# A change to a kernel

A Trainium2 kernel in Tile for eight cores. Each change is traced through the code before it is run; then its result is given, and at the end why.

## The inputs

From the reference program:

~~~python
kernel_name = 'mk_macaron_d1_jaxref_r4_9fc58e'
_drawn_inputs = setup_float32
def setup_float32(seed: int=0):
    np.random.seed(seed)
    _w = jnp.asarray
    def _L0_attn_setup():
        import math
        import jax, jax.numpy as jnp
        import numpy as np
        N_HEAD = 16
        X_INT = -100.0
        Y_INT = 1.0
        POWER = 2
        DIVISOR = 1000.0
        def polymax(x):
            m = Y_INT / X_INT
            lin_cond = (x >= X_INT) & (x <= 0)
            x_lin = jnp.where(lin_cond, x, 0.0)
            lin = jnp.where(lin_cond, m * x_lin + Y_INT, 0.0)
            pos_cond = x > 0
            x_pos = jnp.where(pos_cond, x, 0.0)
            poly = jnp.where(pos_cond, x_pos ** POWER + Y_INT, 0.0)
            return (poly + lin) / DIVISOR
        key = jax.random.key(0)
        k1, k2, k3 = jax.random.split(key, 3)
        B, T, C = (2, 512, 256)
        x = jax.random.normal(k1, (B, T, C), dtype=jnp.float32)
        W_attn = jax.random.normal(k2, (C, 3 * C), dtype=jnp.float32) * (1.0 / math.sqrt(C))
        W_proj = jax.random.normal(k3, (C, C), dtype=jnp.float32) * (1.0 / math.sqrt(C))
        return {'x': x, 'W_attn': W_attn, 'W_proj': W_proj}
    _L0_attn_in = _L0_attn_setup()
    def _L0_ffn_setup():
        import jax, jax.numpy as jnp
        import numpy as np
        key = jax.random.key(0)
        k1, k2, k3, k4, k5 = jax.random.split(key, 5)
        d_in, d_out, r = (256, 256, 32)
        x = jax.random.normal(k1, (8, 2048, d_in), dtype=jnp.float32)
        W = jax.random.normal(k2, (d_out, d_in), dtype=jnp.float32) * (1.0 / np.sqrt(d_in))
        b = jax.random.normal(k3, (d_out,), dtype=jnp.float32) * 0.01
        V_r = jax.random.normal(k4, (d_in, r), dtype=jnp.float32) * (1.0 / np.sqrt(d_in))
        C = jax.random.normal(k5, (d_out, r), dtype=jnp.float32) * (1.0 / np.sqrt(r))
        return {'x': x, 'W': W, 'b': b, 'V_r': V_r, 'C': C}
    _L0_ffn_in = _L0_ffn_setup()
    _d = {'L0_attn_x': _L0_attn_in['x'], 'L0_attn_W_attn': _L0_attn_in['W_attn'], 'L0_attn_W_proj': _L0_attn_in['W_proj'], 'L0_ffn_W': _L0_ffn_in['W'], 'L0_ffn_b': _L0_ffn_in['b'], 'L0_ffn_V_r': _L0_ffn_in['V_r'], 'L0_ffn_C': _L0_ffn_in['C']}
    _x0 = _d['L0_attn_x']
    _d['L0_attn_x'] = jax.random.normal(jax.random.fold_in(jax.random.key(0), 1), (4, 2048, 256), dtype=_x0.dtype)
    del _x0
    return _d
def setup_float32(seed=0):
    import zlib
    import numpy as np
    out = dict(_drawn_inputs(seed))
    spreads = {}
    factors = {'L0_ffn_b': 6.456}
    for name, (base, spread) in spreads.items():
        noise = np.random.default_rng([zlib.crc32(name.encode()), seed]).standard_normal(out[name].shape)
        drawn = base * np.exp(spread * noise) if base else spread * noise
        out[name] = jnp.asarray(drawn.astype(out[name].dtype))
    for name, factor in factors.items():
        out[name] = (out[name] * factor).astype(out[name].dtype)
    return out
def setup_inputs():
    return {k: jnp.asarray(v).astype(jnp.bfloat16) for k, v in setup_float32(0).items()}
~~~

## The kernel

This version passes the check below.

~~~python
import concourse.bass as bass
from concourse import mybir
BF = mybir.dt.bfloat16
F32 = mybir.dt.float32
ALU = mybir.AluOpType
AF = mybir.ActivationFunctionType
ET = mybir.EngineType
P = 128
H = 64
NCH = 8
EPS = 1e-5
GROUPS = [list(range(8))]
QS = 25.0
def input_shard_spec():
    return {"L0_attn_x": (("core_a", "core_b"), None, None)}
def kernel(tc, ins, outs):
    nc = tc.nc
    with tc.sbuf_pool(name="const", bufs=1) as cp:
        bufs = dict(
            ev=[cp.tile([P, 8, 512], BF, name=f"ev{g}") for g in range(4)],
            every=[cp.tile([P, 8, 256], BF, name=f"every{c}") for c in range(NCH)],
        )
        with tc.collective(replica_groups=GROUPS, sems=12,
                           shared_outs=[t[:] for t in bufs["ev"] + bufs["every"]]) as cc:
            body(tc, nc, ins, outs, cp, bufs, cc)
def body(tc, nc, ins, outs, cp, bufs, cc):
    x_in = ins["L0_attn_x"]
    w_attn = ins["L0_attn_W_attn"]
    w_proj = ins["L0_attn_W_proj"]
    w_ffn = ins["L0_ffn_W"]
    b_ffn = ins["L0_ffn_b"]
    v_r = ins["L0_ffn_V_r"]
    c_r = ins["L0_ffn_C"]
    out = outs[0]
    w_sb = cp.tile([P, 2, 256], BF, name="w_sb")
    nc.scalar.dma_start(out=w_sb[:], in_=w_ffn[:, :].rearrange("(a p) d -> p a d", p=P))
    vr_sb = cp.tile([P, 2, 32], BF, name="vr_sb")
    nc.scalar.dma_start(out=vr_sb[:], in_=v_r[:, :].rearrange("(a p) r -> p a r", p=P))
    pid = nc.sync.partition_id()
    half = pid % 2
    peer = nc.s_assert_within(pid + 1 - 2 * half, 0, 7)
    xv = x_in[:, :, :].rearrange("b (c four p) d -> (b four) p c d", four=4, p=H)
    x_own = cp.tile([P, NCH, 256], BF, name="x_own")
    for s in (slice(0, 2), slice(2, 4), slice(4, 8)):
        nc.sync.dma_start(out=x_own[0:H, s, :], in_=xv[bass.ds(half, 1), :, s, :].rearrange("o p c d -> (o p) c d"))
        nc.sync.dma_start(out=x_own[H:P, s, :], in_=xv[bass.ds(3 - half, 1), :, s, :].rearrange("o p c d -> (o p) c d"))
    c_sb = cp.tile([P, 2, 32], BF, name="c_sb")
    nc.scalar.dma_start(out=c_sb[:], in_=c_r[:, :].rearrange("(a p) r -> p a r", p=P))
    b_sb = cp.tile([1, 256], BF, name="b_sb")
    nc.scalar.dma_start(out=b_sb[:], in_=b_ffn[:].rearrange("(o d) -> o d", o=1))
    nc.scalar.preload_act_table_set("sqrt_and_others")
    wkv = cp.tile([P, 2, 512], BF, name="wkv")
    nc.sync.dma_start(out=wkv[:], in_=w_attn[:, 256:768].rearrange("(a p) d -> p a d", p=P))
    wq_raw = cp.tile([P, 2, 256], BF, name="wq_raw")
    nc.sync.dma_start(out=wq_raw[:], in_=w_attn[:, 0:256].rearrange("(a p) d -> p a d", p=P))
    ident = cp.tile([P, P], BF, name="ident")
    ones_row = cp.tile([1, P], BF, name="ones_row")
    eps_t = cp.tile([P, 1], F32, name="eps_t")
    gtab = cp.tile([P, 2], F32, name="gtab")
    gate = cp.tile([P, 1], F32, name="gate")
    wp = cp.tile([P, 4, 256], BF, name="wp")
    wq = cp.tile([P, 2, 4, P], BF, name="wq")
    wk = cp.tile([P, 2, 4, P], BF, name="wk")
    aug = cp.tile([P, 4], F32, name="aug")
    aug1 = cp.tile([P, 1], F32, name="aug1")
    bdm = cp.tile([P, 4], F32, name="bdm")
    mlo = cp.tile([P, 1], F32, name="mlo")
    mhi = cp.tile([P, 1], F32, name="mhi")
    glo = cp.tile([P, 1], F32, name="glo")
    ghi = cp.tile([P, 1], F32, name="ghi")
    cmask = cp.tile([P, 2, 4, H], F32, name="cmask")
    nmask = cp.tile([P, 2, 4, H], F32, name="nmask")
    kT = cp.tile([P, 4, 16, P], BF, name="kT")
    qT = cp.tile([P, 4, NCH, P], BF, name="qT")
    kn = cp.tile([P, 4, 16, 32], BF, name="kn")
    vn = cp.tile([P, 16, 256], BF, name="vn")
    x1o = cp.tile([P, NCH, 256], BF, name="x1o")
    sbd = cp.tile([P, NCH, 2, 4, 4, 32], BF, name="sbd")
    U = cp.tile([P, 16, 4, 16], F32, name="U")
    weff = cp.tile([P, 2, 256], BF, name="weff")
    bh = cp.tile([1, 256], BF, name="bh")
    xT1 = [cp.tile([P, 2, 256], BF, name=f"xh2T{g}") for g in range(4)]
    XT = [cp.tile([P, 2, 2, 2, P], BF, name=f"XT{g}") for g in range(4)]
    load = {"act": 0.0, "dve": 0.0, "pool": 0.0}
    with tc.manual_schedule(engines={ET.PE, ET.Activation, ET.DVE, ET.Pool, ET.SP}):
        nc.gpsimd.memset(ident[:].bitcast(F32), 0.0)
        nc.gpsimd.affine_select(out=ident[:], in_=ident[:], pattern=[[-1, P]], compare_op=ALU.not_equal,
                                fill=1.0, base=0, channel_multiplier=1)
        nc.vector.memset(gtab[:, 0:1], 0.0)
        nc.vector.memset(gtab[:, 1:2], 1.0)
        nc.sync.dma_start(out=gate[:], in_=gtab[:, bass.ds(half, 1)])
        nc.vector.memset(eps_t[:], EPS)
        nc.vector.memset(ones_row[:], 1.0)
        nc.vector.memset(mlo[:], 0.0)
        nc.vector.memset(mlo[0:H, :], 1.0)
        nc.vector.memset(wp[:].bitcast(F32), 0.0)
        for hh in range(4):
            nc.sync.dma_start(
                out=wp[32 * hh : 32 * hh + 16, :, :],
                in_=w_proj[:, :].rearrange("(hg hh e) d -> hh e hg d", hg=4, hh=4)[hh],
            )
        nc.vector.memset(wq[:].bitcast(F32), 0.0)
        nc.vector.memset(wk[:].bitcast(F32), 0.0)
        nc.vector.memset(U[:, 0], 0.0)
        def consts_pool():
            nc.gpsimd.memset(aug[:], 0.0)
            nc.gpsimd.affine_select(out=aug[:], in_=aug[:], pattern=[[-32, 4]], compare_op=ALU.not_equal,
                                    fill=1.0, base=-16, channel_multiplier=1)
            nc.gpsimd.memset(bdm[:], -1.0)
            nc.gpsimd.affine_select(out=bdm[:], in_=bdm[:], pattern=[[-32, 4]], compare_op=ALU.is_ge,
                                    fill=0.0, base=0, channel_multiplier=1)
            nc.gpsimd.affine_select(out=bdm[:], in_=bdm[:], pattern=[[32, 4]], compare_op=ALU.is_ge,
                                    fill=0.0, base=31, channel_multiplier=-1)
            for a in range(2):
                nc.gpsimd.tensor_scalar(
                    out=wk[:, a].rearrange("p g (h r) -> p g h r", r=32)[:, :, :, 0:16],
                    in0=wkv[:, a, 0:256].rearrange("p (g h r) -> p g h r", g=4, h=4),
                    scalar1=1.0, scalar2=0.0, op0=ALU.mult, op1=ALU.add)
                nc.gpsimd.tensor_scalar(
                    out=wq[:, a].rearrange("p g (h r) -> p g h r", r=32)[:, :, :, 0:16],
                    in0=wq_raw[:, a].rearrange("p (g h r) -> p g h r", g=4, h=4),
                    scalar1=QS, scalar2=0.0, op0=ALU.mult, op1=ALU.add)
        def consts_pool2():
            nc.gpsimd.memset(kn[:].bitcast(F32)[:, :, :, 8:16], 0.0)
            nc.gpsimd.memset(kn[:, :, :, 16:17], 1.0)
            nc.gpsimd.memset(cmask[:], 1.0)
            nc.gpsimd.affine_select(out=cmask[0:H, 0], in_=cmask[0:H, 0], pattern=[[0, 4], [1, H]], compare_op=ALU.is_ge,
                                    fill=0.0, base=0, channel_multiplier=-1)
            nc.gpsimd.affine_select(out=cmask[:, 1], in_=cmask[:, 1], pattern=[[0, 4], [1, H]], compare_op=ALU.is_ge,
                                    fill=0.0, base=H, channel_multiplier=-1)
            nc.gpsimd.memset(sbd[:].bitcast(F32).rearrange("p c w g h r -> p (c w g h) r")[:, :, 8:16], 0.0)
        def rstd_a(pool, mv, n, tag):
            sd = pool.tile([P, n, 1], F32, name=f"sd_{tag}", tag=f"sd_{tag}")
            nc.scalar.activation(sd[:], mv[:, :, 1:2], AF.Sqrt, bias=eps_t[:])
            return sd
        def rstd_b(pool, mv, sd, n, tag):
            rs = pool.tile([P, n, 1], F32, name=f"rs_{tag}", tag=f"rs_{tag}")
            nc.vector.reciprocal(rs[:], sd[:])
            nm = pool.tile([P, n, 1], F32, name=f"nm_{tag}", tag=f"nm_{tag}")
            nc.vector.scalar_tensor_tensor(out=nm[:], in0=mv[:, :, 0:1], scalar=-1.0, in1=rs[:],
                                           op0=ALU.mult, op1=ALU.mult)
            return rs, nm
        kmap = [0, 1, 2, 3]
        def proj_steps(g, psum):
            steps = []
            def kv_step(u, w):
                b = 4 * g + 2 * u + w
                st = {}
                def pe():
                    st["p"] = ps = psum()
                    for k in range(2):
                        nc.tensor.matmul(ps[:], XT[g][:, k, u, w, :], wkv[:, k, :], start=(k == 0), stop=(k == 1))
                def ev():
                    ps = st["p"]
                    kd, ks = kn[:, 2 * u + w, :, 0:16], ps[:, 0:256].rearrange("p (h r) -> p h r", h=16)
                    if load["act"] + 0.53 < load["dve"] + 0.66:
                        nc.scalar.copy(kd, ks)
                        nc.scalar.copy(vn[:, b, :], ps[:, 256:512])
                        load["act"] += 0.53
                    else:
                        nc.vector.tensor_copy(out=kd, in_=ks)
                        nc.vector.tensor_copy(out=vn[:, b, :], in_=ps[:, 256:512])
                        load["dve"] += 0.66
                return pe, ev
            def k_step(hg):
                st = {}
                def pe():
                    st["p"] = ps = psum()
                    for k in range(2):
                        nc.tensor.matmul(ps[:], wk[:, k, hg, :], XT[g][:, k].rearrange("p c w i -> p (c w i)"),
                                         start=(k == 0), stop=(k == 1))
                def ev():
                    dst = kT[:, hg, 4 * g : 4 * g + 4, :].rearrange("p b i -> p (b i)")
                    if load["act"] + 0.478 < load["dve"] + 0.598:
                        nc.scalar.copy(dst, st["p"][:])
                        load["act"] += 0.478
                    else:
                        nc.vector.tensor_copy(out=dst, in_=st["p"][:])
                        load["dve"] += 0.598
                return pe, ev
            def q_step(hp):
                st = {}
                def pe():
                    st["p"] = ps = psum()
                    for u in range(2):
                        for k in range(2):
                            nc.tensor.matmul(ps[:, 256 * u : 256 * u + 256], wq[:, k, 2 * hp + u, :], xT1[g][:, k, :],
                                             start=(k == 0), stop=(k == 1), skip_group_check=True)
                def ev():
                    qd = qT[:, 2 * hp : 2 * hp + 2, 2 * g : 2 * g + 2, :].rearrange("p u c i -> p u (c i)")
                    qs = st["p"][:].rearrange("p (u i) -> p u i", u=2)
                    if load["act"] + 0.57 < load["dve"] + 0.6:
                        nc.scalar.activation(qd, qs, AF.Identity, bias=aug1[:])
                        load["act"] += 0.57
                    else:
                        nc.vector.tensor_scalar(out=qd, in0=qs, scalar1=aug1[:], scalar2=None, op0=ALU.add)
                        load["dve"] += 0.6
                return pe, ev
            def state_step(u):
                c = 2 * g + u
                st = {}
                def pe():
                    st["p"] = ps = psum()
                    for w in range(2 if c < NCH - 1 else 1):
                        for hg in range(4):
                            for hh in range(4):
                                h = 4 * hg + hh
                                o = w * 64 + hg * 16
                                nc.tensor.matmul(ps[32 * hh : 32 * hh + 32, o : o + 16], kn[:, 2 * u + w, h, :],
                                                 vn[:, 2 * c + w, 16 * h : 16 * h + 16], start=True, stop=True,
                                                 skip_group_check=True)
                def ev():
                    sp = st["p"][:, 0:128].rearrange("p (w g r) -> p w g r", w=2, g=4)
                    for w in range(2 if c < NCH - 1 else 1):
                        b = 2 * c + w
                        nc.vector.tensor_tensor(out=U[:, b + 1], in0=sp[:, w], in1=U[:, b], op=ALU.add)
                    nc.gpsimd.tensor_tensor(
                        sbd[:, c].rearrange("p w g h r -> p (w g) h r")[:, :, :, 0:16],
                        U[:, 2 * c : 2 * c + 2].rearrange("p w g r -> p (w g) r").unsqueeze(2).to_broadcast([P, 8, 4, 16]),
                        bdm[:].unsqueeze(1).unsqueeze(3).to_broadcast([P, 8, 4, 16]), ALU.mult)
                    load["dve"] += 0.27
                    load["pool"] += 1.0
                return pe, ev
            for u in range(2):
                for w in range(2):
                    steps.append(kv_step(u, w))
            steps += [k_step(hg) for hg in range(4)]
            steps += [q_step(0), q_step(1), state_step(0), state_step(1)]
            return steps
        with tc.sbuf_pool(name="small", bufs=2) as small:
            with tc.sbuf_pool(name="p1", bufs=4) as wp1, tc.psum_pool(name="ps1", bufs=2) as ps1:
                T = [dict() for _ in range(NCH)]
                mv1 = {}
                sd1 = {}
                rn1 = {}
                def weights():
                    nc.scalar.mul(bh[:], b_sb[:], 0.5)
                    rt = ps1.tile([P, 512], BF, name="rt", tag="T")
                    vrT = cp.tile([32, 512], BF, name="vrT")
                    for a in range(2):
                        nc.tensor.transpose(rt[0:32, a * P : a * P + P], vr_sb[:, a, :], ident[:])
                        nc.tensor.transpose(rt[0:32, 256 + a * P : 256 + a * P + P], c_sb[:, a, :], ident[:])
                    nc.scalar.copy(vrT[:], rt[0:32, :])
                    for k in range(2):
                        wps = ps1.tile([P, 256], F32, name="wps", tag="X", bufs=3)
                        for ob in range(2):
                            nc.tensor.matmul(wps[:, ob * P : ob * P + P], w_sb[:, ob, k * P : k * P + P], ident[:],
                                             start=(ob == 0), stop=False, skip_group_check=True)
                        nc.tensor.matmul(wps[:], vrT[:, k * P : k * P + P], vrT[:, 256:512], start=False, stop=True,
                                         skip_group_check=True)
                        nc.scalar.mul(weff[:, k, :], wps[:], 0.5)
                def bn1(t):
                    g = t // 2
                    if t % 2 == 0:
                        mv1[g] = wp1.tile([P, 2, 2], F32, name="mv1")
                    st = wp1.tile([P, 6], F32, name="st")
                    nc.vector.bn_stats(st[:], x_own[:, t, :])
                    nc.vector.bn_aggr(mv1[g][:, t % 2, :], st[:])
                    if t % 2 == 1:
                        sd1[g] = rstd_a(wp1, mv1[g], 2, "a")
                def rn(g):
                    rn1[g] = rstd_b(wp1, mv1[g], sd1[g], 2, "a")
                def xh(t):
                    g = t // 2
                    rs, nm = rn1[g]
                    T[t]["xh"] = x = wp1.tile([P, 256], BF, name="xh", bufs=8)
                    nc.gpsimd.tensor_scalar(out=x[:], in0=x_own[:, t, :], scalar1=rs[:, t % 2], scalar2=nm[:, t % 2],
                                            op0=ALU.mult, op1=ALU.add)
                def peA(t):
                    T[t]["X"] = X = ps1.tile([P, 256], F32, name="X", tag="X", bufs=3)
                    nc.tensor.matmul(X[:], ident[:], x_own[:, t, :], start=True, stop=False, skip_group_check=True)
                    nc.tensor.matmul(X[:], ones_row[:], bh[:], start=False, stop=False, skip_group_check=True)
                    Tt = ps1.tile([P, 2, P], BF, name="Tt", tag="T")
                    for k in range(2):
                        nc.tensor.transpose(Tt[:, k, :], T[t]["xh"][:, k * P : k * P + P], ident[:])
                    T[t]["xT"] = xT = wp1.tile([P, 2, P], BF, name="xT")
                    nc.scalar.copy(xT[:], Tt[:])
                def peB(t):
                    X, xT = T[t]["X"], T[t]["xT"]
                    for k in range(2):
                        nc.tensor.matmul(X[:], xT[:, k, :], weff[:, k, :], start=False, stop=(k == 1), skip_group_check=True)
                    nc.scalar.copy(x1o[:, t, :], X[:])
                def bn2(t):
                    st = wp1.tile([P, 6], F32, name="st2")
                    nc.vector.bn_stats(st[:], x1o[:, t, :])
                    T[t]["mv"] = mv = wp1.tile([P, 1, 2], F32, name="mv2")
                    nc.vector.bn_aggr(mv[:, 0, :], st[:])
                    T[t]["sd"] = rstd_a(wp1, mv, 1, "b")
                def xh2(t):
                    rs, nm = rstd_b(wp1, T[t]["mv"], T[t]["sd"], 1, "b")
                    T[t]["xh2"] = x = wp1.tile([P, 256], BF, name="xh2")
                    nc.vector.tensor_scalar(out=x[:], in0=x1o[:, t, :], scalar1=rs[:, 0], scalar2=nm[:, 0],
                                            op0=ALU.mult, op1=ALU.add)
                def peC(t):
                    g = t // 2
                    Tt = ps1.tile([P, 2, P], BF, name="T2", tag="T")
                    for k in range(2):
                        nc.tensor.transpose(Tt[:, k, :], T[t]["xh2"][:, k * P : k * P + P], ident[:])
                    nc.scalar.copy(xT1[g][:, :, (t % 2) * P : (t % 2) * P + P], Tt[:])
                    if t % 2 == 1:
                        send(g)
                def place(g, src, who):
                    for w in range(2):
                        o = H * (w ^ who)
                        nc.sync.dma_start(
                            out=XT[g][:, :, :, w, o : o + H].rearrange("p k c i -> p (k c) i"),
                            in_=src.rearrange("p (kc w i) -> p kc w i", kc=4, w=2)[:, :, w, :])
                def send(g):
                    ev = bufs["ev"][g]
                    inc = cc.remote_dma_broadcast_einops(ev[:], xT1[g][:].rearrange("p k i -> p (k i)"),
                                                         remote_sem=cc.sems[g], repeat="R p f -> S p R f")
                    cc.wait_inc(cc.sems[g], inc, acquire=[ev[:]])
                    place(g, xT1[g][:].rearrange("p k i -> p (k i)"), 0)
                    place(g, ev[:, bass.ds(peer, 1), :].rearrange("p o f -> p (o f)"), 1)
                def ps_proj():
                    return ps1.tile([P, 512], F32, name="pq", tag="Q", bufs=3)
                wm = ps_proj()
                zero = wp1.tile([P, 512], BF, name="zero", bufs=1)
                nc.vector.memset(zero[:].bitcast(F32), 0.0)
                for _ in range(8):
                    nc.tensor.matmul(wm[:], zero[:, 0:P], zero[:], start=True, stop=True, skip_group_check=True)
                for t in range(4):
                    bn1(t)
                weights()
                rn(0)
                xh(0), xh(1)
                bn1(4), bn1(5)
                rn(1)
                xh(2), xh(3)
                bn1(6), bn1(7)
                rn(2), rn(3)
                for t in range(4, 8):
                    xh(t)
                consts_pool()
                stages = [(0, peA), (5, peC), (1, peB), (4, xh2), (2, bn2)]
                for k in range(NCH + 5):
                    for lag, fn in stages:
                        if 0 <= k - lag < NCH:
                            fn(k - lag)
                    if k == 6:
                        nc.vector.tensor_reduce(out=aug1[:], in_=aug[:], axis=mybir.AxisListType.X, op=ALU.max)
                        nc.vector.scalar_tensor_tensor(out=bdm[:], in0=aug[:], scalar=1.0001e4, in1=bdm[:],
                                                       op0=ALU.mult, op1=ALU.add)
                        nc.vector.tensor_scalar(out=bdm[:], in0=bdm[:], scalar1=1e4, scalar2=None, op0=ALU.min)
                consts_pool2()
                nc.vector.tensor_scalar(out=mhi[:], in0=mlo[:], scalar1=-1.0, scalar2=1.0, op0=ALU.mult, op1=ALU.add)
                nc.vector.scalar_tensor_tensor(out=glo[:], in0=mhi[:], scalar=gate[:], in1=mlo[:],
                                               op0=ALU.mult, op1=ALU.add)
                nc.vector.tensor_tensor(out=ghi[:], in0=mlo[:], in1=gate[:], op=ALU.mult)
                nc.vector.tensor_scalar(out=ghi[:], in0=ghi[:], scalar1=-1.0, scalar2=1.0, op0=ALU.mult, op1=ALU.add)
                nc.vector.tensor_scalar(out=cmask[:, 0], in0=cmask[:, 0], scalar1=glo[:], scalar2=None, op0=ALU.mult)
                nc.vector.tensor_scalar(out=cmask[:, 1], in0=cmask[:, 1], scalar1=ghi[:], scalar2=None, op0=ALU.mult)
                nc.vector.tensor_scalar(out=nmask[:], in0=cmask[:], scalar1=-1.0, scalar2=None, op0=ALU.mult)
                for g in range(1):
                    steps = proj_steps(g, ps_proj)
                    prev = None
                    for pe, ev in steps:
                        pe()
                        if prev:
                            prev()
                        prev = ev
                    prev()
            load.update(act=0.0, dve=0.0, pool=0.0)
            with tc.sbuf_pool(name="at", bufs=8) as at, tc.sbuf_pool(name="ep", bufs=3) as ep, \
                    tc.psum_pool(name="psA", bufs=3) as psA, \
                    tc.psum_pool(name="psY", bufs=1) as psY, tc.psum_pool(name="psG", bufs=1) as psG:
                slots = []
                for c in range(NCH):
                    mk = lambda kind, b, t: dict(c=c, kind=kind, b=b, t=t)
                    seq = []
                    F = list(range(4 * c // 2))
                    if not F:
                        seq += [[mk("dd", 0, 0), mk("a", 0, 1)], [mk("a", 0, 0), mk("dd", 0, 1)]]
                    else:
                        seq += [[mk("full", F[0], 0), mk("full", F[0], 1)],
                                [mk("dd", 2 * c, 0), mk("full", F[1], 1)],
                                [mk("a", 2 * c, 0), mk("a", 2 * c, 1)],
                                [mk("full", F[1], 0), mk("dd", 2 * c, 1)]]
                        seq += [[mk("full", b, 0), mk("full", b, 1)] for b in F[2:]]
                    for i, s in enumerate(seq):
                        slots.append(dict(c=c, items=s, first=(i == 0), last=(i == len(seq) - 1)))
                ys = {}
                chains = []
                front = []
                proj = []
                for g in (1, 2, 3):
                    proj += [(a, b, g) for a, b in proj_steps(g, lambda: psG.tile([P, 512], F32, name="pg", tag="g"))]
                need = {g: min(i for i, S in enumerate(slots) if S["c"] == 2 * g) for g in (1, 2, 3)}
                def score_ops(I):
                    c, b, t, kind, sc = I["c"], I["b"], I["t"], I["kind"], I["sc"]
                    ops = []
                    for hg in range(4):
                        for u in range(2):
                            ps = slice(32 * (2 * t + u), 32 * (2 * t + u) + 32)
                            if kind == "full":
                                ops.append((sc[:, u, hg * P : hg * P + P], kT[ps, hg, b, :], qT[ps, hg, c, :]))
                            elif kind == "a":
                                ops.append((sc[:, u, hg * H : hg * H + H], kT[ps, hg, b, :], qT[ps, hg, c, H:P]))
                    if kind == "dd":
                        for hg in range(4):
                            for w in range(2):
                                for u in range(2):
                                    ps = slice(32 * (2 * t + u), 32 * (2 * t + u) + 32)
                                    o = w * 256 + hg * H
                                    ops.append((sc[:, u, o : o + H], kT[ps, hg, b + w, :], qT[ps, hg, c, w * H : w * H + H]))
                    return ops
                def merge(l0, l1, k):
                    res = []
                    i = j = 0
                    while i < len(l0) or j < len(l1):
                        res += l0[i : i + k] + l1[j : j + k]
                        i += k
                        j += k
                    return res
                def do_scores(n):
                    for I in slots[n]["items"]:
                        I["r"] = at.tile([P, 2, 512], BF, name="r", bufs=10)
                        if I["kind"] == "dd":
                            I["lm"] = at.tile([P, 2, 512], BF, name="lm", tag="lm", bufs=2)
                        I["sc"] = psA.tile([P, 2, 512], F32, name="sc")
                    for o, l, r in merge(*[score_ops(I) for I in slots[n]["items"]], 2):
                        nc.tensor.matmul(o, l, r, start=True, stop=True, skip_group_check=True)
                def relu(dst, src, n):
                    a, d = 0.051 + n * 0.000833, 0.065 + n * 0.00104
                    if load["act"] + a <= load["dve"] + d:
                        load["act"] += a
                        nc.scalar.activation(dst, src, AF.Relu)
                    else:
                        load["dve"] += d
                        nc.vector.tensor_scalar(out=dst, in0=src, scalar1=0.0, scalar2=None, op0=ALU.max)
                mb = cmask[:].rearrange("p w g i -> p (w g i)").unsqueeze(1).to_broadcast([P, 2, 512])
                nb = nmask[:].rearrange("p w g i -> p (w g i)").unsqueeze(1).to_broadcast([P, 2, 512])
                def do_evac(n):
                    items = slots[n]["items"]
                    for I in items:
                        if I["kind"] == "dd":
                            load["dve"] += 2.27
                    for I in items:
                        kind, r, sc = I["kind"], I["r"], I["sc"]
                        if kind == "full":
                            relu(r[:], sc[:], 1024)
                        elif kind == "a":
                            relu(r[:, :, 0:256], sc[:, :, 0:256], 512)
                        else:
                            nc.vector.scalar_tensor_tensor(out=r[:], in0=sc[:], scalar=0.0, in1=mb, op0=ALU.max, op1=ALU.mult)
                            nc.vector.scalar_tensor_tensor(out=I["lm"][:], in0=sc[:], scalar=-1e4, in1=nb,
                                                           op0=ALU.add, op1=ALU.mult)
                def do_square(n):
                    for I in slots[n]["items"]:
                        r = I["r"]
                        I["r2"] = r2 = at.tile([P, 2, 512], BF, name="r2", bufs=7)
                        w = 256 if I["kind"] == "a" else 512
                        f = w / 512
                        np_ = 0
                        if load["pool"] + 1.107 * f <= load["dve"] + 0.6 * f:
                            load["pool"] += 1.107 * f
                            np_ = 1
                            nc.gpsimd.tensor_tensor(r2[:, 0, 0:w], r[:, 0, 0:w], r[:, 0, 0:w], ALU.mult)
                        load["dve"] += 0.07 + 0.267 * f * (2 - np_)
                        nc.vector.tensor_tensor(r2[:, np_:2, 0:w], r[:, np_:2, 0:w], r[:, np_:2, 0:w], ALU.mult)
                def av_ops(I):
                    b, t, kind, r, r2 = I["b"], I["t"], I["kind"], I["r"], I["r2"]
                    passes = [r, r2] if kind != "dd" else [r, I["lm"], r2]
                    units = {"full": [(b, 0, 0, P)], "a": [(b, 0, H, P)], "dd": [(b, 0, 0, H), (b + 1, 256, H, P)]}[kind]
                    ops = []
                    for rr in passes:
                        for vb, c0, y0, y1 in units:
                            n = y1 - y0
                            for hg in range(4):
                                for u in range(2):
                                    hh = 2 * t + u
                                    h = 4 * hg + hh
                                    ops.append((hh, hg, y0, y1, vn[:, vb, 16 * h : 16 * h + 16],
                                                rr[:, u, c0 + hg * n : c0 + hg * n + n]))
                    return ops
                def do_av(n):
                    S = slots[n]
                    c = S["c"]
                    if S["first"]:
                        y = psY.tile([P, 4, P], F32, name="y")
                        ys[c] = y
                        for w in range(2):
                            for hg in range(4):
                                nc.tensor.matmul(y[:, hg, w * H : w * H + H],
                                                 sbd[:, c, w, hg].rearrange("p h r -> p (h r)"),
                                                 qT[:, hg, c, w * H : w * H + H],
                                                 start=(hg == 0 and w == 0), stop=False, skip_group_check=True)
                    y = ys[c]
                    for hh, hg, y0, y1, l, r in merge(*[av_ops(I) for I in S["items"]], 2):
                        nc.tensor.matmul(y[32 * hh : 32 * hh + 16, hg, y0:y1], l, r, start=False, stop=False,
                                         skip_group_check=True)
                    if S["last"]:
                        yT = ep.tile([P, 4, P], BF, name="yT", bufs=3)
                        nc.scalar.mul(yT[:], y[:], 1e-7)
                        load["act"] += 0.48
                        chains.append([max(n + LAG + 2, 8), phase3(c, yT)])
                def phase3(c, yT):
                    st = {}
                    def x_pe():
                        X = psG.tile([P, 512], F32, name="X3", tag="g")
                        st["X"] = X
                        nc.tensor.matmul(X[:, 0:256], ident[:], x1o[:, c, :], start=True, stop=False, skip_group_check=True)
                        for hg in range(4):
                            nc.tensor.matmul(X[:, 0:256], yT[:, hg, :], wp[:, hg, :], start=False, stop=(hg == 3),
                                             skip_group_check=True)
                    def x_ev():
                        st["x2"] = x2 = ep.tile([P, 256], F32, name="x2")
                        nc.scalar.copy(x2[:], st["X"][:, 0:256])
                        st3 = ep.tile([P, 6], F32, name="st3")
                        nc.vector.bn_stats(st3[:], st["X"][:, 0:256])
                        st["mv"] = mv3 = ep.tile([P, 1, 2], F32, name="mv3")
                        nc.vector.bn_aggr(mv3[:, 0, :], st3[:])
                        load["act"] += 0.27
                        load["dve"] += 0.45
                    def sq():
                        st["sd"] = rstd_a(ep, st["mv"], 1, "c")
                        load["act"] += 0.19
                    def xh3():
                        rs3, nm3 = rstd_b(ep, st["mv"], st["sd"], 1, "c")
                        st["xh"] = x = ep.tile([P, 256], BF, name="xh3")
                        nc.vector.tensor_scalar(out=x[:], in0=st["x2"][:], scalar1=rs3[:, 0], scalar2=nm3[:, 0],
                                                op0=ALU.mult, op1=ALU.add)
                        load["dve"] += 0.5
                    def t_pe():
                        st["T"] = Tt = psG.tile([P, 2, P], BF, name="T3", tag="g")
                        for k in range(2):
                            nc.tensor.transpose(Tt[:, k, :], st["xh"][:, k * P : k * P + P], ident[:])
                    def t_ev():
                        st["xT"] = xT = ep.tile([P, 2, P], BF, name="xT3")
                        nc.scalar.copy(xT[:], st["T"][:])
                        load["act"] += 0.27
                    def f_pe():
                        st["F"] = F = psG.tile([P, 512], F32, name="F3", tag="g")
                        nc.tensor.matmul(F[:, 0:256], ones_row[:], bh[:], start=True, stop=False, skip_group_check=True)
                        for k in range(2):
                            nc.tensor.matmul(F[:, 0:256], st["xT"][:, k, :], weff[:, k, :], start=False, stop=(k == 1),
                                             skip_group_check=True)
                    def f_ev():
                        st["o"] = o_t = ep.tile([P, 256], BF, name="o_t", bufs=3)
                        nc.vector.tensor_tensor(out=o_t[:], in0=st["F"][:, 0:256], in1=st["x2"][:], op=ALU.add)
                        load["dve"] += 0.33
                    def send():
                        every = bufs["every"][c]
                        sem = cc.sems[4 + c]
                        inc = cc.remote_dma_broadcast_einops(every[:], st["o"][:], remote_sem=sem, repeat="R p f -> S p R f")
                        cc.wait_inc(sem, inc, acquire=[every[:]])
                        ov = out[:, :, :].rearrange("b (c four p) d -> c four p b d", four=4, p=H)
                        ev = every[:].rearrange("p (b two) d -> p b two d", two=2)
                        for w in range(2):
                            for two in range(2):
                                q = two if w == 0 else 3 - two
                                nc.sync.dma_start(out=ov[c, q], in_=ev[H * w : H * w + H, :, two, :])
                    return [("pe", x_pe, x_ev, 2), ("ew", sq, None, 1), ("ew", xh3, None, 2), ("pe", t_pe, t_ev, 3),
                            ("pe", f_pe, f_ev, 2), ("ew", send, None, 0)]
                def slot(n):
                    for fn in front:
                        fn()
                    front.clear()
                    pes = []
                    if proj and any(sum(1 for e in proj if e[2] <= g) >= need[g] - n - 1 for g in {e[2] for e in proj}):
                        pe, ev, _ = proj.pop(0)
                        pes.append(pe)
                        front.append(ev)
                    for ch in chains[:2]:
                        if ch[0] > n and n < N + LAG:
                            continue
                        kind, fn, ev, gap = ch[1][0]
                        if kind == "pe":
                            if pes:
                                continue
                            pes.append(fn)
                            front.append(ev)
                        else:
                            fn()
                        ch[1].pop(0)
                        ch[0] = n + gap
                    chains[:] = [ch for ch in chains if ch[1]]
                    if not pes and proj:
                        pe, ev, _ = proj.pop(0)
                        pes.append(pe)
                        front.append(ev)
                    if n < N:
                        do_scores(n)
                        do_evac(n)
                    for fn in pes:
                        fn()
                    if 1 <= n <= N:
                        do_square(n - 1)
                    if LAG <= n <= N + LAG - 1:
                        do_av(n - LAG)
                    if n < 7 and len(pes) == 1 and front and proj:
                        front.pop(0)()
                        pe, ev, _ = proj.pop(0)
                        pe()
                        front.append(ev)
                N = len(slots)
                LAG = 3
                n = 0
                while n < N + LAG or chains or front:
                    slot(n)
                    n += 1
~~~

## The check

Each version is built for the chip and then run in the instruction-level simulator with its race detector on. The run must end, and the outputs must be finite and agree with the reference within bounds. A version can fail by a data race, a semaphore race, a deadlock, NaN or inf, wrong values, a read of memory that it has not written, or a refusal by the build. The simulator fills memory that was never written with NaN and refuses most reads of bytes that still belong to an earlier tile. Tile gives a tile its slot at its first write; tiles of one tag take their slots in the order in which the code first writes them, while other ready work may be reordered; a deadlock over slots is found when the kernel is built.

## Change 1, to the kernel above

~~~diff
--- before.py
+++ after.py
@@ -38,7 +38,9 @@
     nc.scalar.dma_start(out=vr_sb[:], in_=v_r[:, :].rearrange("(a p) r -> p a r", p=P))
     pid = nc.sync.partition_id()
     half = pid % 2
-    peer = nc.s_assert_within(pid + 1 - 2 * half, 0, 7)
+    pv = nc.vector.partition_id()
+    peer = nc.vector.s_assert_within(pv + 1 - 2 * (pv % 2), 0, 7) if hasattr(nc.vector, "s_assert_within") else \
+        nc.s_assert_within(pv + 1 - 2 * (pv % 2), 0, 7)
     xv = x_in[:, :, :].rearrange("b (c four p) d -> (b four) p c d", four=4, p=H)
     x_own = cp.tile([P, NCH, 256], BF, name="x_own")
     for s in (slice(0, 2), slice(2, 4), slice(4, 8)):
@@ -74,6 +76,7 @@
     qT = cp.tile([P, 4, NCH, P], BF, name="qT")
     kn = cp.tile([P, 4, 16, 32], BF, name="kn")
     vn = cp.tile([P, 16, 256], BF, name="vn")
+    zero = cp.tile([P, P], BF, name="zero")
     x1o = cp.tile([P, NCH, 256], BF, name="x1o")
     sbd = cp.tile([P, NCH, 2, 4, 4, 32], BF, name="sbd")
     U = cp.tile([P, 16, 4, 16], F32, name="U")
@@ -81,11 +84,14 @@
     bh = cp.tile([1, 256], BF, name="bh")
     xT1 = [cp.tile([P, 2, 256], BF, name=f"xh2T{g}") for g in range(4)]
     XT = [cp.tile([P, 2, 2, 2, P], BF, name=f"XT{g}") for g in range(4)]
+    PRE = 2
     load = {"act": 0.0, "dve": 0.0, "pool": 0.0}
     with tc.manual_schedule(engines={ET.PE, ET.Activation, ET.DVE, ET.Pool, ET.SP}):
         nc.gpsimd.memset(ident[:].bitcast(F32), 0.0)
         nc.gpsimd.affine_select(out=ident[:], in_=ident[:], pattern=[[-1, P]], compare_op=ALU.not_equal,
                                 fill=1.0, base=0, channel_multiplier=1)
+        nc.vector.memset(zero[:].bitcast(F32), 0.0)
+        nc.vector.memset(kT[:, 0, 0:4, :].bitcast(F32), 0.0)
         nc.vector.memset(gtab[:, 0:1], 0.0)
         nc.vector.memset(gtab[:, 1:2], 1.0)
         nc.sync.dma_start(out=gate[:], in_=gtab[:, bass.ds(half, 1)])
@@ -225,8 +231,8 @@
                 for w in range(2):
                     steps.append(kv_step(u, w))
             steps += [k_step(hg) for hg in range(4)]
-            steps += [q_step(0), q_step(1), state_step(0), state_step(1)]
-            return steps
+            steps += [state_step(0), state_step(1)]
+            return [q_step(0), q_step(1)], steps
         with tc.sbuf_pool(name="small", bufs=2) as small:
             with tc.sbuf_pool(name="p1", bufs=4) as wp1, tc.psum_pool(name="ps1", bufs=2) as ps1:
                 T = [dict() for _ in range(NCH)]
@@ -302,7 +308,7 @@
                 def place(g, src, who):
                     for w in range(2):
                         o = H * (w ^ who)
-                        nc.sync.dma_start(
+                        nc.vector.tensor_copy(
                             out=XT[g][:, :, :, w, o : o + H].rearrange("p k c i -> p (k c) i"),
                             in_=src.rearrange("p (kc w i) -> p kc w i", kc=4, w=2)[:, :, w, :])
                 def send(g):
@@ -310,15 +316,15 @@
                     inc = cc.remote_dma_broadcast_einops(ev[:], xT1[g][:].rearrange("p k i -> p (k i)"),
                                                          remote_sem=cc.sems[g], repeat="R p f -> S p R f")
                     cc.wait_inc(cc.sems[g], inc, acquire=[ev[:]])
+                def place_own(g):
                     place(g, xT1[g][:].rearrange("p k i -> p (k i)"), 0)
-                    place(g, ev[:, bass.ds(peer, 1), :].rearrange("p o f -> p (o f)"), 1)
+                def place_other(g):
+                    place(g, bufs["ev"][g][:, bass.ds(peer, 1), :].rearrange("p o f -> p (o f)"), 1)
                 def ps_proj():
                     return ps1.tile([P, 512], F32, name="pq", tag="Q", bufs=3)
                 wm = ps_proj()
-                zero = wp1.tile([P, 512], BF, name="zero", bufs=1)
-                nc.vector.memset(zero[:].bitcast(F32), 0.0)
                 for _ in range(8):
-                    nc.tensor.matmul(wm[:], zero[:, 0:P], zero[:], start=True, stop=True, skip_group_check=True)
+                    nc.tensor.matmul(wm[:], zero[:], kT[:, 0, 0:4, :], start=True, stop=True, skip_group_check=True)
                 for t in range(4):
                     bn1(t)
                 weights()
@@ -337,6 +343,8 @@
                     for lag, fn in stages:
                         if 0 <= k - lag < NCH:
                             fn(k - lag)
+                    if k >= 7 and k % 2 == 1:
+                        place_own((k - 7) // 2)
                     if k == 6:
                         nc.vector.tensor_reduce(out=aug1[:], in_=aug[:], axis=mybir.AxisListType.X, op=ALU.max)
                         nc.vector.scalar_tensor_tensor(out=bdm[:], in0=aug[:], scalar=1.0001e4, in1=bdm[:],
@@ -351,15 +359,20 @@
                 nc.vector.tensor_scalar(out=cmask[:, 0], in0=cmask[:, 0], scalar1=glo[:], scalar2=None, op0=ALU.mult)
                 nc.vector.tensor_scalar(out=cmask[:, 1], in0=cmask[:, 1], scalar1=ghi[:], scalar2=None, op0=ALU.mult)
                 nc.vector.tensor_scalar(out=nmask[:], in0=cmask[:], scalar1=-1.0, scalar2=None, op0=ALU.mult)
-                for g in range(1):
-                    steps = proj_steps(g, ps_proj)
-                    prev = None
-                    for pe, ev in steps:
-                        pe()
-                        if prev:
-                            prev()
-                        prev = ev
-                    prev()
+                load.update(act=0.0, dve=0.0, pool=0.0)
+                steps = [q for g in range(4) for q in proj_steps(g, ps_proj)[0]]
+                steps.append((lambda: place_other(0), lambda: None))
+                for g in range(PRE):
+                    steps += proj_steps(g, ps_proj)[1]
+                    if g < 3:
+                        steps.insert(len(steps) - 3, (lambda g=g: place_other(g + 1), lambda: None))
+                prev = None
+                for pe, ev in steps:
+                    pe()
+                    if prev:
+                        prev()
+                    prev = ev
+                prev()
             load.update(act=0.0, dve=0.0, pool=0.0)
             with tc.sbuf_pool(name="at", bufs=8) as at, tc.sbuf_pool(name="ep", bufs=3) as ep, \
                     tc.psum_pool(name="psA", bufs=3) as psA, \
@@ -383,9 +396,11 @@
                 chains = []
                 front = []
                 proj = []
-                for g in (1, 2, 3):
-                    proj += [(a, b, g) for a, b in proj_steps(g, lambda: psG.tile([P, 512], F32, name="pg", tag="g"))]
-                need = {g: min(i for i, S in enumerate(slots) if S["c"] == 2 * g) for g in (1, 2, 3)}
+                for g in range(PRE, 4):
+                    if g < 3:
+                        proj.append((lambda: None, lambda g=g: place_other(g + 1), g))
+                    proj += [(a, b, g) for a, b in proj_steps(g, lambda: psG.tile([P, 512], F32, name="pg", tag="g"))[1]]
+                need = {g: min(i for i, S in enumerate(slots) if S["c"] == 2 * g) for g in range(PRE, 4)}
                 def score_ops(I):
                     c, b, t, kind, sc = I["c"], I["b"], I["t"], I["kind"], I["sc"]
                     ops = []
@@ -486,6 +501,7 @@
                                                  qT[:, hg, c, w * H : w * H + H],
                                                  start=(hg == 0 and w == 0), stop=False, skip_group_check=True)
                     y = ys[c]
+                    nc.tensor.matmul(y[:, 0:2, :], zero[:], wkv[:, 0, 0:256], start=False, stop=False, skip_group_check=True)
                     for hh, hg, y0, y1, l, r in merge(*[av_ops(I) for I in S["items"]], 2):
                         nc.tensor.matmul(y[32 * hh : 32 * hh + 16, hg, y0:y1], l, r, start=False, stop=False,
                                          skip_group_check=True)
~~~

### Trace

1. The diff, hunk by hunk.
- `pv = nc.vector.partition_id()` puts the value behind `peer` on the vector engine; `half` stays on sync.
- `zero = cp.tile([P, P], BF)` is a const tile of 256 B per partition; the `wp1` tile of 1024 B goes.
- `PRE = 2`; memsets of `zero` and of `kT[:, 0, 0:4, :]`.
- `proj_steps` returns a pair: the q steps, and the rest (4 kv, 4 k, 2 state).
- `place` turns from `nc.sync.dma_start` into `nc.vector.tensor_copy`.
- `send` loses its two `place` calls; `place_own(g)` and `place_other(g)` are new.
- The warm-up matmuls read `zero` and `kT`.
- The stage loop gains `if k >= 7 and k % 2 == 1: place_own((k - 7) // 2)`.
- The tail of phase 1 runs q for all g, `place_other(0)`, and projections 0 and 1, with `place_other(1)` and `place_other(2)` inserted.
- `proj` holds groups 2 and 3, with `place_other(3)` in front of group 2.
- `do_av` gains a zero matmul into `y[:, 0:2, :]`.

2. Does `peer` keep its value? For pid 0, pv % 2 = 0 gives 1; for pid 5, 5 + 1 - 2 = 4. Both match the old formula. The only user is `bufs["ev"][g][:, bass.ds(peer, 1), :]` inside a vector copy, so the register's engine matches its reader. Which `s_assert_within` branch is taken is not visible; the range 0 to 7 holds either way.

3. Warm-up operands. `zero[:]` is [128, 128] and `kT[:, 0, 0:4, :]` is [128, 4, 128], so 512 fp32 columns go to `wm`, one 2 KiB bank. Both are memset by `nc.vector.memset(zero[:].bitcast(F32), 0.0)` and the `kT` memset beforehand. The k steps overwrite that part of `kT` later, and those writes are tracked. `wm` is never evacuated; its slot of tag "Q" (3 bufs) goes on to later tiles. These bytes are written in time.

4. Vector copy legality. Destination `XT[g][:, :, :, w, o:o+H]` has k stride 512 and c stride 256, so (k c) is 4 steps of 256. It is [128, 4, 64] against a source of the same shape, all bf16 in SBUF, starting at partition 0. One tensor input is used, so no two-input quadrant question arises.

5. Which columns does each `place` fill? With who = 0: w = 0 writes columns 0:64 and w = 1 writes 64:128. With who = 1: w = 0 writes 64:128 and w = 1 writes 0:64. A full `XT[g]` therefore needs both calls for every g; each covers exactly half.

6. Who calls `place_other`? g = 0 through the appended step. In the PRE loop, g = 0 inserts `place_other(1)` and g = 1 inserts `place_other(2)`, each at `len(steps) - 3`, just before the last k step. `proj` for g = 2 starts with `place_other(3)` as an `ev`. The loop's g = 3 adds none. So 0, 1, 2 and 3 are all called, each ahead of its group's kv steps. Their source `ev` is acquired by `cc.wait_inc(..., acquire=[ev[:]])` in `send`, which comes earlier in code.

7. Who calls `place_own`? The loop is `for k in range(NCH + 5)`, so k runs from 0 to 12. The condition needs k odd and at least 7: k = 7, 9, 11. The arguments are (7-7)//2 = 0, (9-7)//2 = 1 and (11-7)//2 = 2. The value 3 would need k = 13, which the range never reaches.

8. Are the three made calls in time? `peC` has lag 5 and calls `send(g)` on odd t: t = 1 at k = 6, t = 3 at k = 8, t = 5 at k = 10, t = 7 at k = 12. So `place_own(0)` at 7 finds `xT1[0]` complete, and likewise 1 at 9 and 2 at 11. `xT1[3]` is finished at k = 12, after which the loop ends.

9. Is `place_own(3)` called elsewhere? Behind the loop the additions name only `place_other`. `send(3)` no longer places. No memset touches `XT`; the tiles come from `cp.tile` alone, and nothing else writes them. So `XT[3][:, :, :, 0, 0:64]` and `XT[3][:, :, :, 1, 64:128]` are never written.

10. Who reads them? `proj` includes group 3's steps. `kv_step(u, w)` issues `nc.tensor.matmul(ps[:], XT[g][:, k, u, w, :], wkv[:, k, :], ...)` over all 128 columns, and `k_step` reads `XT[g][:, k]` whole. The first kv step of group 3, u = 0 and w = 0, already takes columns 0:64 unwritten. Those columns go into rows 0 to 63 of `ps`, then `kn` and `vn`.

11. Does that read really run? `need[3]` is the first slot of c = 6, and c = 6 and 7 depend on blocks 12 to 15. `slot` pops `proj` until it is empty, so the read is executed on every core.

12. Remaining places. `kn` has four block slots reused per group: group 1's first kv evacuation comes in code after group 0's `state_step(1)` matmuls, so it is a tracked write after read. Hoisted q steps read `xT1[g]`, complete by k = 12, and `aug1`, reduced at k = 6.

13. Zero matmul in `do_av`: 128 × 256 into the `y` bank, with `start=False`, following the sbd group whose first matmul clears the bits and whose eight outputs cover all 512 columns. By the Trainium skill's PSUM page, a set bit means add. Zero weights times finite `wkv` add 0. `wkv` is loaded by DMA, so the sum is unchanged.

14. Waiting: `place_other` makes the vector queue wait for a peer's data, yet all four sends precede every `place_other` in code and their data depend only on local work. No cycle between cores shows in the printed lines.

15. Weighing. The missing `place_own(3)` is certain on every schedule and every core. It is first met when group 3's kv matmul reads half-filled `XT[3]`, before any NaN could reach an output. Since the bytes are in a const tile with no earlier writer, the read is of never-written memory. The forecast is a failure as an unwritten read, with NaN as the nearest alternative label.

Verdict before the run: it reads memory that it has not written, or goes out of bounds (chance of passing: 3 in 100).

### Result

The version read memory that it had not written, or went out of bounds.

~~~text
concourse.bass_interp.WorkerFailure: Worker process crashed during simulation: 1 (exit code 1), 2 (exit code 1), 3 (exit code 1), 4 (exit code 1), 5 (exit code 1), 6 (exit code 1), 7 (exit code 1), 8 (exit code 1)
Worker 1 raised RuntimeError: Attempt to read data for sbuf tensor XT3_193 (id: 59) accessed memory that's partially uninitialized
(The other workers' errors are in this exception's `raised`, and on stderr.)
~~~

## Trying a fix

Steps 7 and 9 found this fault. `XT3` in the message is `XT[3]`: `place_own` runs only for 0, 1 and 2, and "partially uninitialized" fits the missing own half. A repair has to place it after `send(3)` has its data and before group 3's matmuls.

~~~diff
--- before.py
+++ after.py
@@ -361,4 +361,5 @@
                 nc.vector.tensor_scalar(out=nmask[:], in0=cmask[:], scalar1=-1.0, scalar2=None, op0=ALU.mult)
                 load.update(act=0.0, dve=0.0, pool=0.0)
+                place_own(3)
                 steps = [q for g in range(4) for q in proj_steps(g, ps_proj)[0]]
                 steps.append((lambda: place_other(0), lambda: None))
~~~

After the stage loop `xT1[3]` is complete, so the added call fills the own columns of `XT[3]`, and `place_other(3)` fills the rest before any group 3 projection. It adds two vector copies, no tile and no semaphore count. The failed run had already built the zero matmuls and the copies with the `peer` index. What remains is a hidden race or value fault in later, unreached code; the tracing shows none, so a pass is likely. Chance of passing: 90 in 100.

The patched version passed the check.

The run confirms that the missing own half of group 3 was the only fault the check meets; the patched version was not run on a chip. The patch cures the fault: it supplies the missing data and gives up no part of the change. The two copies stand in the vector queue ahead of the hoisted q evacuations. They could also stand beside `place_other(3)` in `proj`, since `xT1[3]` is a const tile.

## Why change 1 failed

The rule comes from the stated check: bytes must be written before a matmul reads them, and having been allocated in a const tile does not count. Before the change, `send(g)` itself made both `place` calls, so every group that was sent also had its own half filled.

A chip would be harmed too (not run): by the code, keys and values of group 3's own half would be computed from whatever bytes lay in SBUF.

The trace in hindsight. The forecast was right. Steps 7 and 9 decided it, and step 6 holds on recount.

The result settles that the unwritten read is met before any NaN is reported. The patched version's pass bears out steps 13 and 14 for the simulator: the zero matmul and the moved waits remain there. Step 2 left the `s_assert_within` branch open, without relying on it.

To carry over. When a per-group call moves from the function that produced the data into a loop with its own index test, list the indices that the loop really reaches and compare them with every group that is read later.
